# A change to a kernel

A Trainium2 kernel in raw Bass. Each change is traced through the code before it is run; then its result is given, and at the end why.

## The kernel

This version passes the check below. Parts that the changes do not touch are left out, as marked.

~~~python
from contextlib import ExitStack
import concourse.bass as bass
from concourse import mybir
ALU = mybir.AluOpType
ACT = mybir.ActivationFunctionType
AX = mybir.AxisListType.X
F32 = mybir.dt.float32
BF16 = mybir.dt.bfloat16
I32 = mybir.dt.int32
P = 128
NODES = 125
BIG = float(2.0 ** 100)
NO_SCORE = -float(2.0 ** 97)
PAD_DST = 30000
PAD_LO = 200
KT = 4
GE = KT * P
def ds(start, n):
    return bass.ds(start, n)
def loop(eng, lo, hi, step=1):
    return eng.bass.Fori(lo, hi, step, engines=(eng.engine,), hint_back_edge=True)
def wait(eng, sem, value):
    if isinstance(value, int) and value <= 0:
        return
    eng.wait_ge(sem, value)
def wait_pool(pool, tick, sem, value):
    if isinstance(value, int) and value <= 0:
        return
    pool.wait_ge(sem, value)
    pool.sem_inc(tick, 1)
class Chain:
    def __init__(self, eng, sem, tick=None):
        self.eng, self.sem, self.tick, self.base, self.n = eng, sem, tick, 0, 0
    def __call__(self, ins):
        self.n += 1
        ins.then_inc(self.sem, 1)
        self.eng.wait_ge(self.sem, self.base + self.n)
    def mark(self, ins):
        self.n += 1
        ins.then_inc(self.sem, 1)
    def sync(self):
        self.eng.wait_ge(self.sem, self.base + self.n)
    def loop(self, hi, step, per, body):
        assert hi % step == 0
        before = self.base + self.n
        with loop(self.eng, 0, hi - step + 1, step) as i0:
            self.base, self.n = i0 * per + before, 0
            body(i0, step)
            self.eng.sem_inc(self.tick, 1)
            assert self.n == per * step, (self.n, per)
        self.base, self.n = before + hi * per, 0
BLOCK_BACK = 4
def blocks_from(eng, table, i0, n, top):
    _, v = eng.bass.values_load_multi_w_load_instructions(
        table[0:1, ds(i0 + BLOCK_LEAD - BLOCK_BACK, n + BLOCK_BACK)], engines=(eng.engine,), min_val=0, max_val=top,
        skip_runtime_bounds_check_because="the table is held below the number of blocks")
    return v
BLOCK_LEAD = 8
LAG = 3
UNROLL = 8
def pipelined(eng, n, body, table=None, top=0, link=None):
    def steps(i0, count, flags):
        v = blocks_from(eng, table, i0, UNROLL if count == UNROLL else 0, top) if table is not None else None
        for u in range(count):
            body(i0 + u, u, flags(u), (lambda d, u=u: v[BLOCK_BACK + u - d]))
    steps(0, UNROLL, lambda u: (True, u >= 1, u >= 2, u >= 3))
    before = link.base + link.n if link else 0
    with loop(eng, UNROLL, n - UNROLL + 1, UNROLL) as i0:
        if link:
            link.base, link.n = (i0 - UNROLL) * PER_GROUP + before, 0
        steps(i0, UNROLL, lambda u: (True,) * 4)
        assert not link or link.n == PER_GROUP * UNROLL, link.n
    if link:
        link.base, link.n = (n - UNROLL) * PER_GROUP + before, 0
    steps(n, LAG, lambda u: (False, u < 1, u < 2, True))
PER_GROUP = 8
def gnn_kernel(nc, x, src, dst, typ, relT, fc_w, fc_b, w_ih, w_hh, h_col, h_mat, b_ih, b_hh, out):
    N, C = x.shape
    E = src.shape[0]
# ... lines 80 to 90 stand in the diff
    MIN_ROUNDS = -(-(-(-E // GE)) // UNROLL)
    NGD = -(-(-(-E // GE)) // 8) * 8
    GP = NGD // 4
    GLAST = E // GE
    TD = NGD * KT
    W = 128
    ONE, SC = C, C + 1
    FLAT = C * C
    KC = FLAT // P
    RC = 3 * FLAT // 512
    PC = KC // 4
    RING = 4
    K_HIST = 2 * (RC // 3)
    HISTS = (TD - 8) // (2 * RC - K_HIST) // 8 * 8
    AB = 2 * NB + 2
    with ExitStack() as ctx:
        def sb(name, shape, dt=F32):
# ... lines 108 to 114 stand in the diff
        iota_f = sb("iota_f", [P, 512])
        iota_b = sb("iota_b", [P, 256], BF16)
        ident_f = sb("ident_f", [P, P])
        ident_b = sb("ident_b", [P, P], BF16)
        x0 = sb("x0", [P, NB, C])
        p12 = sb("p12", [P, 2 * R])
        group_block = sb("group_block", [P, BLOCK_LEAD + NG], I32)
        n_extra = sb("n_extra", [P, 1], I32)
        window0 = sb("window0", [P, NGD], I32)
        n_sweeps = sb("n_sweeps", [P, 1], I32)
        rel_dst = sb("rel_dst", [P, NGD, KT])
        src_cols = sb("src_cols", [P, NGD, KT], I32)
        dis = sb("dis", [P, NB])
        weight = sb("weight", [P, C])
        const_rdy = sem("const_rdy")
        rec_e = sb("rec_e", [P, T1, 4], I32)
        rec = rec_e[0:PS, 0:ES, :]
        row = sb("row", [PS, ES], I32)
        stage_row = sb("stage_row", [PS, 2, 16], I32)
        stage_rec = sb("stage_rec", [PS, 2, 16, 4], I32)
        tick = sem("tick")
        staged = [sem(f"staged{h}") for h in range(2)]
        scattered = [sem(f"scattered{h}") for h in range(2)]
        def stage_scatter(sp, b, h):
            wait(sp, scattered[h], b * 256)
            t0 = b * 32 + h * 16
            sp.dma_start(stage_row[:, h, :], row[:, ds(t0, 16)]).then_inc(staged[h], 16)
            sp.dma_start(stage_rec[:, h].rearrange("p t f -> p (t f)"),
                         rec[:, ds(t0, 16), :].rearrange("p t f -> p (t f)")).then_inc(staged[h], 16)
        def scatter(pool, b, h):
# ... lines 145 to 151 stand in the diff
                return ph.enter_context(nc.sbuf_tensor(name, shape, dt))
            def ps1(name, shape, dt=F32):
                return ph.enter_context(nc.psum_tensor(name, shape, dt))
            def sem1(name):
                return ph.enter_context(nc.semaphore(name))
            iota_i = sb1("iota_i", [P, 512], I32)
            part_i = sb1("part_i", [P, 1], I32)
            part_f = sb1("part_f", [P, 1])
            tri = sb1("tri", [P, P])
            ones = sb1("ones", [P, P])
            idx_i = sb1("idx_i", [PS, 3, ES], I32)
            blk_b = sb1("blk_b", [PS, ES], BF16)
            one_b = sb1("one_b", [PS, ES], BF16)
            mask_b = sb1("mask_b", [PS, ES], BF16)
            mask_2 = sb1("mask_2", [PS, 2, max(b - a for a, b in zip(CUTS, CUTS[1:]))], BF16)
            cum = sb1("cum", [PS, 2, mask_2.shape[2]])
            buf_b = sb1("buf_b", [P, max(ES, TD)])
# ... lines 169 to 175 stand in the diff
            n_groups_i = sb1("n_groups_i", [P, NB], I32)
            n_groups = sb1("n_groups", [P, NB])
            end_group = sb1("end_group", [P, NB])
            gb = sb1("gb", [P, NG])
            blank = sb1("blank", [P, 32, 4], I32)
            grp_dst = sb1("grp_dst", [GP, 4, GE], I32)
            grp_src = sb1("grp_src", [GP, 4, GE], I32)
            grp_f = sb1("grp_f", [GP, 4, GE])
            grp_hi = sb1("grp_hi", [GP, 4, GE])
            lowest = sb1("lowest", [GP, 4])
            highest = sb1("highest", [GP, 4])
# ... lines 187 to 193 stand in the diff
            lo_hot = sb1("lo_hot", [P, 8, P], BF16)
            hi_hot = sb1("hi_hot", [P, 8, 64], BF16)
            h_sb = sb1("h_sb", [P, KC])
            ring = sb1("ring", [P, RING, 4, 512])
            gate_row = sb1("gate_row", [1, 2, 512])
            ps_small = ps1("ps_small", [P, 2, 256])
            ps_t = ps1("ps_t", [P, 2, 512])
            ps_gate = ps1("ps_gate", [1, 2, 512])
            ps_deg = ps1("ps_deg", [P, 512])
            iota_rdy, idx_ld, grp_ld, h_ld, x_ld = map(sem1, ("iota_rdy", "idx_ld", "grp_ld", "h_ld", "x_ld"))
            dv, blank_rdy, blank_st, grp_set = map(sem1, ("dv", "blank_rdy", "blank_st", "grp_set"))
            cnt_rdy, pre_rdy, row_rdy, rec_rdy = map(sem1, ("cnt_rdy", "pre_rdy", "row_rdy", "rec_rdy"))
            grp_rdy, tp_rdy, tp_used, lim_rdy, lim_t = map(sem1, ("grp_rdy", "tp_rdy", "tp_used", "lim_rdy", "lim_t"))
            piece_ld = [sem1(f"piece_ld{i}") for i in range(RING)]
# ... lines 208 to 222 stand in the diff
                        n = min(GP, GLAST - c * GP)
                        sp.dma_start(t[0:n, c, :], v[c * GP * GE:(c * GP + n) * GE].rearrange("(p e) -> p e", e=GE)
                                     ).then_inc(grp_ld, 16)
                    n = E - GLAST * GE
                    sp.dma_start(t[GLAST - 3 * GP:GLAST - 3 * GP + 1, 3, 0:n],
                                 v[GLAST * GE:E].rearrange("(p e) -> p e", p=1)).then_inc(grp_ld, 16)
                sp.dma_start(h_sb[:], h_col).then_inc(h_ld, 16)
                for start, end, c in parts:
                    sp.wait_ge(row_rdy, c + 1)
                    if c == 0:
                        sp.wait_ge(rec_rdy, 3)
                        for h in range(2):
                            stage_scatter(sp, 0, h)
                    with loop(sp, max(1, start // 32), end // 32) as b:
                        for h in range(2):
                            stage_scatter(sp, b, h)
            @block.gpsimd
# ... lines 240 to 245 stand in the diff
                pool.wait_ge(rec_rdy, 3)
                pool.wait_ge(blank_st, 16)
                for h in range(2):
                    scatter(pool, 0, h)
                for start, end, c in parts:
                    pool.wait_ge(row_rdy, c + 1)
                    with loop(pool, max(1, start // 32), end // 32) as b:
                        for h in range(2):
                            scatter(pool, b, h)
            @block.scalar
            def _(act):
                act.wait_ge(blank_rdy, 2)
                act.dma_start(rec_d.rearrange("(p t) f -> p t f", p=P).rearrange("p (a b) f -> p a (b f)", b=32),
                              blank[:].rearrange("p b f -> p (b f)").unsqueeze(1).broadcast_to([P, T1 // 32, 128])
# ... lines 260 to 270 stand in the diff
                def evacuate(k, s):
                    act.wait_ge(piece_used, (k + 1) * PC)
                    act.activation(gate_row[:, s, :], ps_gate[:, s, :], ACT.Copy).then_inc(gate_cp, 1)
                    act.wait_ge(gate_cp, k + 1)
                    act.dma_start(gate_d[ds(k, 1), :], gate_row[:, s, :]).then_inc(gate_st[s], 16)
                def pieces(k, w, n):
                    for pc in range(PC):
                        wait(act, piece_used, k * PC + pc - RING + 1)
                        act.dma_start(ring[:, pc % RING].rearrange("p q c -> p (q c)"),
                                      w[ds(n, 1), pc].rearrange("a p q c -> (a p) (q c)")).then_inc(piece_ld[pc % RING], 16)
                def stream(k, w, n, s):
                    pieces(k, w, n)
                    if isinstance(k, int) and k == 0:
                        return
                    if not isinstance(k, int) or k > 2:
                        act.wait_ge(gate_st[s], (k - 1 - s) * 8)
                    evacuate(k - 1, s)
                for k in range(4):
                    stream(k, w_ih, k, (k - 1) % 2)
                with loop(act, 4, RC - 1, 2) as k:
                    for u in range(2):
                        stream(k + u, w_ih, k + u, (u - 1) % 2)
                with loop(act, 0, RC - 1, 2) as n:
                    for u in range(2):
                        stream(n + (u + RC), w_hh, n + u, (u - 1) % 2)
                act.wait_ge(gate_st[1], (RC - 1) * 16)
                evacuate(2 * RC - 1, 1)
                for s in range(2):
                    act.wait_ge(gate_st[s], RC * 16)
                act.wait_ge(x_ld, 17)
            @block.tensor
            def _(pe):
                pe.wait_ge(const_rdy, 1)
                pe.wait_ge(cnt_rdy, 1)
                pe.matmul(ps_small[0:PS, 0, 0:NB], lhsT=tri[0:PS, 0:PS], rhs=counts[:], start=True, stop=True)
                pe.matmul(ps_small[:, 1, 0:NB], lhsT=ones[0:PS, :], rhs=counts[:], start=True, stop=True
                          ).then_inc(pre_rdy, 1)
                for i in range(2 * 4 * KT):
                    v, c, k = i // (4 * KT), i // KT % 4, i % KT
                    pe.wait_ge(grp_rdy, v + 1)
                    wait(pe, tp_used, i - 1)
                    pe.transpose(ps_t[:, i % 2, 0:GP], grp_f[:, c, k * P:(k + 1) * P] if v == 0 else
                                 grp_hi[:, c, k * P:(k + 1) * P], ident_f[0:GP, 0:GP]).then_inc(tp_rdy, 1)
                pe.wait_ge(h_ld, 16)
                def chunk(k, s, tile=None):
                    for pc in range(PC):
                        pe.wait_ge(piece_ld[pc % RING], k * (PC // RING * 16) + (pc // RING + 1) * 16)
                        if pc == 0:
                            wait(pe, gate_cp, k - 1)
                        for q in range(4):
                            kc = pc * 4 + q
                            mm = pe.matmul(ps_gate[:, s, :], lhsT=h_sb[:, kc:kc + 1], rhs=ring[:, pc % RING, q, :],
                                           start=(kc == 0), stop=(kc == KC - 1))
                            if q == 3:
                                mm.then_inc(piece_used, 1)
                            if tile is not None:
                                for j in range(kc * HISTS // KC, (kc + 1) * HISTS // KC):
                                    count(tile + j, j % 8)
                def count(i, j, first=False, last=False):
                    pe.wait_ge(hot_rdy, i + 1)
                    pe.matmul(ps_deg[:, 0:NB], lhsT=lo_hot[:, j, :], rhs=hi_hot[:, j, 0:NB], start=first,
                              stop=last, skip_group_check=True).then_inc(hot_used, 1)
                for s in range(2):
                    chunk(s, s)
                with loop(pe, 2, K_HIST - 1, 2) as k0:
                    for s in range(2):
                        chunk(k0 + s, s)
                pe.wait_ge(lim_rdy, 1)
                for c in range(4):
                    pe.transpose(ps_t[:, 0, c * GP:(c + 1) * GP], lowest[:, c:c + 1].broadcast_to([GP, P]),
                                 ident_f[0:GP, 0:GP])
                pe.transpose(ps_t[:, 1, 0:GP], span[:].broadcast_to([GP, P]), ident_f[0:GP, 0:GP]).then_inc(lim_t, 1)
                for j in range(8):
                    count(j, j, first=(j == 0))
                with loop(pe, K_HIST, 2 * RC - 1, 2) as k0:
                    for s in range(2):
                        chunk(k0 + s, s, (k0 - K_HIST) * HISTS + 8 + s * HISTS)
                done = 8 + (2 * RC - K_HIST) * HISTS
                with loop(pe, done, TD - 15, 8) as t0:
                    for j in range(8):
                        count(t0 + j, j)
                for j in range(8):
                    count(TD - 8 + j, j, last=(j == 7))
            @block.vector
            def _(dve):
                link = Chain(dve, dv, dtick1)
# ... lines 357 to 385 stand in the diff
                    for b in range(n):
                        link(dve.scalar_tensor_tensor(
# ... lines 388 to 394 stand in the diff
                dve.wait_ge(pre_rdy, 1)
                link(dve.tensor_scalar(tot[:], ps_small[:, 1, 0:NB], float(GE - 1), None, ALU.add))
                link(dve.tensor_copy(n_groups_i[:], tot[:]))
                link(dve.tensor_scalar(n_groups_i[:], n_groups_i[:], 9, None, ALU.logical_shift_right))
                link(dve.tensor_copy(n_groups[:], n_groups_i[:]))
                link(dve.tensor_tensor_scan(end_group[:], ones[:, 0:NB], n_groups[:], 0.0, ALU.mult, ALU.add))
                link(dve.tensor_tensor(base[:], end_group[0:PS], n_groups[0:PS], ALU.subtract))
                link(dve.scalar_tensor_tensor(out=base[:], in0=base[:], scalar=float(GE), in1=ps_small[0:PS, 0, 0:NB],
                                              op0=ALU.mult, op1=ALU.add))
                def place(b0, n):
                    def mask(b):
                        link.mark(dve.tensor_scalar(mask_2[:, b % 2, 0:w], blk_b[:, t], iota_f[0:PS, ds(b0 + b, 1)], None,
                                                    ALU.is_equal))
                    def add():
                        link.mark(dve.tensor_tensor(pos[:, t], pos[:, t], cum[:, (b - 1) % 2, 0:w], ALU.add))
                    mask(0)
                    for b in range(n):
                        for_b = base[:, ds(b0 + b, 1)]
                        link.sync()
                        link.mark(dve.tensor_tensor_scan(cum[:, b % 2, 0:w], one_b[:, t], mask_2[:, b % 2, 0:w], for_b,
                                                         ALU.mult, ALU.add))
                        if b:
                            add()
                        if b + 1 < n:
                            mask(b + 1)
                        link.sync()
                        link(dve.tensor_scalar(for_b, cum[:, b % 2, w - 1:w], 1.0, None, ALU.mult))
                        link.mark(dve.tensor_tensor(cum[:, b % 2, 0:w], cum[:, b % 2, 0:w], mask_2[:, b % 2, 0:w], ALU.mult))
                    b = n
                    link.sync()
                    add()
                    link.sync()
                for c, (start, end) in enumerate(zip(CUTS, CUTS[1:])):
                    t, w = slice(start, end), end - start
                    link.loop(NB, 10, 5, place)
                    link(dve.tensor_scalar(row[:, t], pos[:, t], -1.0, None, ALU.add))
                    if c == 0:
                        dve.wait_ge(rec_rdy, 3)
                    link.mark(dve.tensor_scalar(idx_i[:, 0, t], row[:, t], P - 1, None, ALU.bitwise_and))
                    link(dve.tensor_scalar(idx_i[:, 1, t], row[:, t], 7, None, ALU.logical_shift_right))
                    dve.scalar_tensor_tensor(out=row[:, t], in0=idx_i[:, 0, t], scalar=float(T1), in1=idx_i[:, 1, t],
                                             op0=ALU.mult, op1=ALU.add).then_inc(row_rdy, 1)
                    if c == 0:
                        dve.wait_ge(grp_ld, 160)
                        link(dve.tensor_copy(grp_f[:], grp_dst[:]))
                        dve.sem_inc(grp_rdy, 1)
                        link(dve.tensor_copy(grp_hi[:], grp_src[:]))
                        dve.sem_inc(grp_rdy, 1)
                        for i in range(2 * 4 * KT):
                            v, q, k = i // (4 * KT), i // KT % 4, i % KT
                            dve.wait_ge(tp_rdy, i + 1)
                            to = (dst_t, src_cols)[v]
                            dve.tensor_copy(to[:, q * GP:(q + 1) * GP, k], ps_t[:, i % 2, 0:GP]).then_inc(tp_used, 1)
                def group(b0, n):
                    for b in range(n):
                        link(dve.scalar_tensor_tensor(out=gb[:], in0=iota_f[:, 0:NG], scalar=end_group[:, ds(b0 + b, 1)],
                                                      in1=gb[:], op0=ALU.is_ge, op1=ALU.add))
                link.loop(NB, 10, 1, group)
                link.mark(dve.memset(group_block[:, 0:BLOCK_LEAD], 0))
                link(dve.tensor_scalar(group_block[:, BLOCK_LEAD:], gb[:], float(NB - 1), None, ALU.min))
                link(dve.tensor_scalar(sw_f[:], end_group[:, NB - 1:NB], float(UNROLL - 1), None, ALU.add))
                link(dve.tensor_copy(n_extra[:], sw_f[:]))
                link(dve.tensor_scalar(n_extra[:], n_extra[:], 3, None, ALU.logical_shift_right))
                link(dve.tensor_copy(sw_f[:], n_extra[:]))
                link(dve.tensor_scalar(n_extra[:], sw_f[:], -float(MIN_ROUNDS), None, ALU.add))
                block_of(grp_dst[:], grp_dst[:])
                link(dve.tensor_copy(grp_hi[:], grp_dst[:]))
                link(dve.tensor_reduce(lowest[:], grp_hi[:], AX, ALU.min))
                link(dve.scalar_tensor_tensor(out=grp_f[:], in0=grp_hi[:], scalar=float(NB), in1=grp_hi[:],
                                              op0=ALU.is_lt, op1=ALU.mult))
                link(dve.tensor_reduce(highest[:], grp_f[:], AX, ALU.max))
                link(dve.tensor_scalar(lowest[:], lowest[:], float(NB - 1), None, ALU.min))
                link(dve.tensor_tensor(highest[:], highest[:], lowest[:], ALU.subtract))
                link(dve.tensor_reduce(span[:], highest[:], AX, ALU.max))
                dve.sem_inc(lim_rdy, 1)
                block_of(dst_ti[:], dst_t[:])
                link(dve.tensor_copy(hi_t, dst_ti[:].rearrange("p g k -> p (g k)")))
                link(dve.scalar_tensor_tensor(out=lo_t, in0=hi_t, scalar=-float(NODES),
                                              in1=dst_t[:].rearrange("p g k -> p (g k)"), op0=ALU.mult, op1=ALU.add))
                def hots(t, j):
                    wait(dve, hot_used, t - 7)
                    dve.tensor_scalar(lo_hot[:, j, :], iota_b[:, 0:P], lo_t[:, ds(t, 1)], None, ALU.is_equal)
                    dve.tensor_scalar(hi_hot[:, j, :], iota_b[:, 0:64], hi_t[:, ds(t, 1)], None, ALU.is_equal
# ... lines 478 to 480 left out
                with loop(dve, 8, TD - 7, 8) as t0:
# ... lines 482 to 484 left out
                link.mark(dve.tensor_copy(win_f[:], ps_t[:, 0, 0:NGD]))
                link.mark(dve.tensor_copy(window0[:], ps_t[:, 0, 0:NGD]))
# ... lines 487 to 490 left out
                link(dve.tensor_scalar(n_sweeps[:], sw_f[:], 1.0, None, ALU.add))
                link(dve.scalar_tensor_tensor(out=rel_dst[:], in0=win_f[:].unsqueeze(2).broadcast_to([P, NGD, KT]),
                                              scalar=-float(NODES), in1=dst_t[:], op0=ALU.mult, op1=ALU.add))
                dve.wait_ge(hot_used, TD)
                link(dve.tensor_scalar(deg[:], ps_deg[:, 0:NB], 1.0, None, ALU.add))
                link(dve.tensor_copy(dis[:], deg[:]))
        tab = sb("tab", [P, NB, W])
        lo_e = sb("lo_e", [P, T1])
        typ_e = sb("typ_e", [P, T1])
        dst_e = sb("dst_e", [P, T1], I32)
# ... lines 501 to 573 left out
        with ExitStack() as ph:
# ... lines 575 to 594 left out
            def _(sp):
                with loop(sp, HIDDEN // 32, ES // 32) as b:
# ... lines 597 to 599 left out
            def _(pool):
                with loop(pool, HIDDEN // 32, ES // 32) as b:
                    for h in range(2):
                        scatter(pool, b, h)
                for h in range(2):
                    pool.wait_ge(scattered[h], ES // 32 * 256)
# ... lines 606 to 613 left out
            def _(dve):
# ... lines 615 to 622 left out
                link.mark(dve.tensor_copy(p12[0:C, 0:R], ps_p[0:C, 0, 0:R]))
                link.mark(dve.tensor_copy(p12[0:C, R:2 * R], ps_p[0:C, 1, 0:R]))
                link.mark(dve.tensor_copy(p12[C:C + 1, R:2 * R], ps_p[C:C + 1, 2, 0:R]))
# ... lines 626 to 630 left out
                link(dve.tensor_tensor(g_sb[:], g_sb[:], b_sb[:], ALU.add))
                dve.tensor_tensor(rz[:], g_sb[:, 0, 0:2, :], g_sb[:, 1, 0:2, :], ALU.add).then_inc(s_rdy, 1)
                dve.wait_ge(rz_rdy, 1)
                link(dve.tensor_tensor(nn[:], rz[:, 0, :], g_sb[:, 1, 2, :], ALU.mult))
                dve.tensor_tensor(nn[:], nn[:], g_sb[:, 0, 2, :], ALU.add).then_inc(n_rdy, 1)
                dve.wait_ge(t_rdy, 1)
                link(dve.tensor_tensor(tmp[:], h0[:], nn[:], ALU.subtract))
                link(dve.tensor_tensor(tmp[:], tmp[:], rz[:, 1, :], ALU.mult))
                link(dve.memset(weight[:], 0.0))
                link(dve.tensor_tensor(weight[0:C, :], tmp[:], nn[:], ALU.add))
# ... lines 641 to 659 left out
        with ExitStack() as ph:
# ... lines 661 to 663 left out
            def _(sp):
                sp.dma_start(rec_e[:].rearrange("p t f -> p (t f)"), rec_d.rearrange("(p t) f -> p (t f)", p=P)
# ... lines 666 to 677 left out
        def finish(dve, step, n, lo, hi):
# ... lines 679 to 683 left out
            step(dve.tensor_tensor(sq, sq, wide(inv), ALU.mult))
            step(dve.tensor_tensor(emb, emb, sq, ALU.add))
            step(dve.tensor_tensor(sq, emb, emb, ALU.mult))
            step(dve.tensor_reduce(inv[:, lo:hi], sq, AX, ALU.add))
# ... lines 688 to 690 left out
            step(dve.tensor_tensor(emb, emb, wide(inv), ALU.mult))
# ... lines 692 to 694 left out
        for hop in range(2):
            with ExitStack() as ph:
# ... lines 697 to 726 left out
                stage_idx = sbh("stage_idx", [P, 2, 16], I32)
# ... lines 728 to 757 left out
                with nc.Block() as block:
# ... lines 759 to 771 left out
                    def _(pool):
                        def half(it, h):
# ... lines 774 to 776 left out
                            for g in range(4):
                                if g:
                                    wait_pool(pool, tick, summed, g0 + g - 7)
                                for k in range(KT):
                                    j = g * KT + k
                                    pool.indirect_dma_start(
                                        out=rows[:, h * 4 + g, k, :], out_offset=None, in_=tab_d[hop],
                                        in_offset=bass.IndirectOffsetOnAxis(ap=stage_idx[:, h, j:j + 1], axis=0)
# ... lines 785 to 872 left out
                    def _(dve):
                        link = Chain(dve, dvh)
                        def body(i, u, stages, block_of):
                            z, a, b, c = stages
                            if b:
# ... lines 878 to 883 left out
                                link.mark(dve.tensor_tensor_reduce(masked[:, p, :], lower[:, p, :], ps_s[:, p, :], 1.0,
                                                                   -3e38, ALU.add, ALU.max, m_group[:, p:p + 1]))
                            def one_hot(k, last=False):
                                if z:
                                    ins = dve.tensor_scalar(hot[:, u % 2, k, :], iota_b[:, 0:P],
                                                            lo_e[:, ds(i * KT + k, 1)], None, ALU.is_equal)
# ... lines 890 to 895 left out
                            if b:
                                link.sync()
                                link.mark(dve.tensor_tensor(m_new[:, p:p + 1], m_run[:, ds(bb, 1)], m_group[:, p:p + 1],
                                                            ALU.max))
                            one_hot(2)
                            if b:
# ... lines 902 to 904 left out
                                dve.tensor_scalar(m_neg[:, p:p + 1], m_group[:, p:p + 1], -1.0, None, ALU.mult
                                                  ).then_inc(masked_rdy, 1)
                            one_hot(3, last=True)
                            if b:
                                wait(dve, masked_rdy, g + 1)
                                link.mark(dve.tensor_scalar(m_run[:, ds(bb, 1)], m_new[:, p:p + 1], 1.0, None, ALU.mult))
                            if a:
                                g, q = i - 1, (u - 1) % 2
                                wait(dve, x_rdy, g + 1)
                                for k in range(KT):
                                    ins = dve.scalar_tensor_tensor(
                                        out=picked[:, k, :], in0=iota_f[:, 0:R], scalar=typ_e[:, ds(g * KT + k, 1)],
                                        in1=ps_x[:, q, k * R:(k + 1) * R], op0=ALU.is_equal, op1=ALU.mult,
                                        accum_out=s_raw[:, q, k:k + 1])
                                    link.mark(ins)
                                wait(dve, s_spread, g - 1)
                                link.sync()
                                dve.scalar_tensor_tensor(out=score[:, q, :], in0=s_raw[:, q, :], scalar=0.2,
                                                         in1=s_raw[:, q, :], op0=ALU.mult, op1=ALU.max
                                                         ).then_inc(score_rdy, 1)
                            if c:
# ... lines 926 to 929 left out
                                link(dve.tensor_scalar(kept[:, q, :], sums_of, alpha[:, q, 0:1], None, ALU.mult))
                                dve.scalar_tensor_tensor(out=sums_of, in0=ps_g[:, q, 0:C + 1], scalar=alpha[:, q, 1:2],
                                                         in1=kept[:, q, :], op0=ALU.mult, op1=ALU.add
# ... lines 933 to 937 left out
        with ExitStack() as ph:
# ... lines 939 to 951 left out
            stage_idx = sbl("stage_src", [P, 2, 16], I32)
            near = sbl("near", [P, 2, KT, 2 * NODES])
            var_rdy, sd_rdy = seml("var_rdy"), seml("sd_rdy")
            def layernorm(dve, link, n, lo=0, hi=NB):
                def wide(v):
                    return v[:, lo:hi].unsqueeze(2).broadcast_to([P, hi - lo, C])
                link(dve.tensor_reduce(mean[:, lo:hi], x0[:, lo:hi], AX, ALU.add))
                link(dve.tensor_scalar(mean[:, lo:hi], mean[:, lo:hi], 1.0 / C, None, ALU.mult))
                link(dve.tensor_tensor(cen[:, lo:hi], x0[:, lo:hi], wide(mean), ALU.subtract))
                link(dve.tensor_tensor(ssq[:, lo:hi], cen[:, lo:hi], cen[:, lo:hi], ALU.mult))
                link(dve.tensor_reduce(var[:, lo:hi], ssq[:, lo:hi], AX, ALU.add))
                dve.tensor_scalar(var[:, lo:hi], var[:, lo:hi], 1.0 / C, 1e-5, ALU.mult, ALU.add).then_inc(var_rdy, 1)
                dve.wait_ge(sd_rdy, n)
                link(dve.reciprocal(var[:, lo:hi], var[:, lo:hi]))
                link(dve.tensor_tensor(x0[:, lo:hi], cen[:, lo:hi], wide(var), ALU.mult))
# ... lines 967 to 969 left out
            with ExitStack() as st:
                x_rdy, y_rdy, y_st, dvy = map(seml, ("x_rdy", "y_rdy", "y_st", "dvy"))
                times_w = Project(st, "y", x0, weight, C, C, x_rdy)
                with nc.Block() as block:
                    @block.vector
                    def _(dve):
                        link = Chain(dve, dvy)
                        left = iter(range(len(cuts4)))
                        def take_next():
                            i = next(left, None)
                            if i is not None:
                                times_w.take(dve, lambda lo, hi, ps: dve.tensor_tensor(
                                    y[:, lo:hi, :], ps, dis[:, lo:hi].unsqueeze(2).broadcast_to([P, hi - lo, C]), ALU.mult), i)
# ... lines 983 to 989 left out
                        for n, (lo, hi) in enumerate(halves):
                            finish(dve, weave(2) if n else link, 3 + n, lo, hi)
                            step = weave(len(cuts4) // 2 - 3) if n else link
                            step(dve.tensor_tensor(x0[:, lo:hi], x0[:, lo:hi], tab[:, lo:hi, 0:C], ALU.add))
# ... lines 994 to 1021 left out
            with nc.Block() as block:
# ... lines 1023 to 1037 left out
                def _(pool):
                    sweeps = pool.value_load(n_sweeps[0:1, 0:1], min_val=1, max_val=NB // 2 + 1)
                    with loop(pool, 0, sweeps) as w:
                        with loop(pool, 0, NGD // 8) as it:
                            for h in range(2):
# ... lines 1043 to 1045 left out
                                for g in range(4):
                                    if g:
                                        wait_pool(pool, tick, summed, f0 + g - 3 + AHEAD)
                                    for k in range(KT):
                                        j = g * KT + k
                                        pool.indirect_dma_start(
                                            out=rows[:, g, k, :], out_offset=None, in_=y_d,
                                            in_offset=bass.IndirectOffsetOnAxis(ap=stage_idx[:, h, j:j + 1], axis=0)
# ... lines 1054 to 1072 left out
                def _(dve):
# ... lines 1074 to 1076 left out
                    def windows(i, f, u):
                        dve.wait_ge(summed, f - 1 + AHEAD)
                        for k in range(KT):
                            ins = dve.tensor_scalar(near[:, u % 2, k, :], iota_f[:, 0:2 * NODES], rel_dst[:, ds(i, 1), k],
                                                    None, ALU.is_equal)
                        ins.then_inc(near_rdy, 1)
                    def add(i, f, w, u):
# ... lines 1084 to 1087 left out
                        dve.tensor_tensor(t, t, ps_g[0:NODES, u % 2, 0:2 * C].rearrange("p (j c) -> p j c", j=2), ALU.add).then_inc(added, 1)
                    with loop(dve, 0, sweeps) as w:
                        f0 = w * NGD
                        windows(0, f0, 0)
                        for u in range(1, 4):
                            windows(u, f0 + u, u)
                            add(u - 1, f0 + u - 1, w, u - 1)
                        with loop(dve, 4, NGD - 3, 4) as i0:
                            for u in range(4):
                                windows(i0 + u, f0 + i0 + u, u)
                                add(i0 + u - 1, f0 + i0 + (u - 1), w, u - 1)
                        add(NGD - 1, f0 + NGD - 1, w, 3)
                        dve.tensor_scalar(rel_dst[:], rel_dst[:], -2.0 * NODES, None, ALU.add).then_inc(dvl, 1)
                        dve.wait_ge(dvl, w + 1)
                        dve.sem_inc(dtick_l, 1)
                    link.base = sweeps
                    for n, (lo, hi) in enumerate(halves):
                        v = y[:, lo:hi]
                        link(dve.tensor_tensor(v, v, total[:, lo:hi, :], ALU.add))
                        link(dve.tensor_tensor(v, v, dis[:, lo:hi].unsqueeze(2).broadcast_to([P, hi - lo, C]), ALU.mult))
                        link(dve.scalar_tensor_tensor(out=x0[:, lo:hi], in0=v, scalar=0.0, in1=x0[:, lo:hi],
                                                      op0=ALU.max, op1=ALU.add))
# ... lines 1110 to 1115 left out
def kernel(**inputs):
# ... lines 1117 to 1133 left out
    args = [nc.dram_tensor(k, v.shape, mybir.dt.from_np(v.dtype), kind="ExternalInput").ap() for k, v in arrays.items()]
    out = nc.dram_tensor("out", a["x"].shape, F32, kind="ExternalOutput").ap()
# ... lines 1136 to 1138 left out
~~~

## The check

Each version is built for the chip and then run in the instruction-level simulator with its race detector on. The run must end, and the outputs must be finite and agree with the reference within bounds. A version can fail by a data race, a semaphore race, a deadlock, NaN or inf, wrong values, a read of memory that it has not written, or a refusal by the build. The simulator fills memory that was never written with NaN and refuses most reads of bytes that still belong to an earlier tile. The race detector takes semaphore waits and drains, with what follows from them, as order. Queue order serves between TensorE's matmuls and transposes, except in the row-tile case below; on another engine it does not order a compute instruction's write after an earlier compute instruction's read, whatever the distance. It also counts as data races, when nothing orders them, two engines on one PSUM bank and 32-partition quadrant, reads included; two matmuls from different row tiles of one tiling mode into one bank and quadrant; and two Pool instructions in which different Q7 cores both read or both write the same 16 partitions, the cores being counted from each operand's start partition. A wait on an engine's compute instruction covers its earlier compute instructions. Most reads of SBUF or PSUM bytes last written under another tensor's name are refused, padding included.

## Change 1, to the kernel above

~~~diff
--- before.py
+++ after.py
@@ -80,11 +80,14 @@
     R = relT.shape[1]
     NB = N // NODES
     assert NB * NODES == N and NODES <= P and NB % 10 == 0 and NB <= 64
-    PS = 125
-    ES = E // PS
-    CUTS = [0, ES * 2 // 25, ES * 6 // 25, ES * 11 // 25, ES * 18 // 25, ES]
-    HIDDEN = ES * 23 // 25
-    assert PS * ES == E and all(c % 32 == 0 for c in CUTS + [HIDDEN])
+    PS = P
+    UNITS = -(-E // (PS * 32))
+    ES = UNITS * 32
+    FULL = E // ES
+    REST = E - FULL * ES
+    assert FULL == PS - 1 and 0 < REST < ES
+    CUTS = [32 * (UNITS * c // 25) for c in (0, 2, 6, 11, 18, 25)]
+    HIDDEN = 32 * (UNITS * 23 // 25)
     NG0 = -(-(E + NB * (GE - 1)) // GE)
     NG = -(-NG0 // 8) * 8
     T1 = NG * KT
@@ -108,7 +111,8 @@
             return ctx.enter_context(nc.sbuf_tensor(name, shape, dt))
         def sem(name):
             return ctx.enter_context(nc.semaphore(name))
-        rec_d = nc.dram_tensor("rec_d", (P * T1, 4), I32).ap()
+        rec_all = nc.dram_tensor("rec_d", (P * T1 + ES, 4), I32).ap()
+        rec_d = rec_all[0:P * T1]
         tab_d = [nc.dram_tensor(f"tab{h}_d", (N, W), F32).ap() for h in range(2)]
         y_d = nc.dram_tensor("y_d", (N, C), F32).ap()
         gate_d = nc.dram_tensor("gate_d", (2 * RC, 512), F32).ap()
@@ -145,7 +149,7 @@
             wait_pool(pool, tick, staged[h], b * 32 + 32)
             for j in range(16):
                 pool.indirect_dma_start(
-                    out=rec_d, out_offset=bass.IndirectOffsetOnAxis(ap=stage_row[:, h, j:j + 1], axis=0),
+                    out=rec_all, out_offset=bass.IndirectOffsetOnAxis(ap=stage_row[:, h, j:j + 1], axis=0),
                     in_=stage_rec[:, h, j, :], in_offset=None).then_inc(scattered[h], 16)
         with ExitStack() as ph:
             def sb1(name, shape, dt=F32):
@@ -169,7 +173,7 @@
             pos = buf_b[0:PS, 0:ES]
             counts = sb1("counts", [PS, NB])
             junk_b = cum[:].rearrange("p a b -> p (a b)").bitcast(BF16)[:, 0:ES]
-            half_off = sb1("half_off", [P, NB])
+            half_off = sb1("half_off", [P, NB + 1])
             sides = sb1("sides", [PS, NB + 1])
             base = sb1("base", [PS, NB])
             tot = sb1("tot", [P, NB])
@@ -187,7 +191,9 @@
             span = sb1("span", [GP, 1])
             dst_t = sb1("dst_t", [P, NGD, KT])
             dst_ti = sb1("dst_ti", [P, NGD, KT], I32)
-            lo_t, hi_t = sb1("lo_t", [P, TD])[:], buf_b[:, 0:TD]
+            lo_b = sb1("lo_b", [P, max(ES, TD)])
+            lo_t, hi_t = lo_b[:, 0:TD], buf_b[:, 0:TD]
+            spare_i = lo_b[:, 0:ES].bitcast(I32)
             win_f = sb1("win_f", [P, NGD])
             sw_f = sb1("sw_f", [P, 1])
             deg = sb1("deg", [P, NB])
@@ -208,15 +214,20 @@
             piece_used, gate_cp = sem1("piece_used"), sem1("gate_cp")
             gate_st = [sem1(f"gate_st{i}") for i in range(2)]
             dtick1 = sem1("dtick1")
-            blk_rdy, side_rdy = sem1("blk_rdy"), sem1("side_rdy")
+            blk_rdy, side_rdy, pad_set = sem1("blk_rdy"), sem1("side_rdy"), sem1("pad_set")
             BY_DVE = NB // 10 // 2 * 10
             hot_rdy, hot_used = sem1("hot_rdy"), sem1("hot_used")
+            SPANS = ((0, FULL // 16 * 16), (FULL // 16 * 16, FULL))
+            IDX_LD = 3 * 16 * (len(SPANS) + 1)
             parts = [(a, min(b, HIDDEN), c) for c, (a, b) in enumerate(zip(CUTS, CUTS[1:]))]
             block = ph.enter_context(nc.Block())
             @block.sync
             def _(sp):
+                sp.wait_ge(pad_set, 1)
                 for i, v in enumerate((src, dst, typ)):
-                    sp.dma_start(idx_i[:, i, :], v.rearrange("(p t) -> p t", p=PS)).then_inc(idx_ld, 16)
+                    for a, b in SPANS:
+                        sp.dma_start(idx_i[a:b, i, :], v[a * ES:b * ES].rearrange("(p t) -> p t", t=ES)).then_inc(idx_ld, 16)
+                    sp.dma_start(idx_i[FULL:PS, i, 0:REST], v[FULL * ES:E].rearrange("(p t) -> p t", p=1)).then_inc(idx_ld, 16)
                 sp.wait_ge(grp_set, 2)
                 for v, t in ((dst, grp_dst), (src, grp_src)):
                     for c in range(4):
@@ -240,6 +251,7 @@
             def _(pool):
                 pool.iota(iota_i[:], pattern=[[1, 512]], base=0, channel_multiplier=0).then_inc(iota_rdy, 1)
                 pool.iota(part_i[:], pattern=[[0, 1]], base=0, channel_multiplier=1).then_inc(iota_rdy, 1)
+                pool.iota(spare_i, pattern=[[P, ES]], base=(T1 + 1) * P, channel_multiplier=0).then_inc(iota_rdy, 1)
                 pool.memset(grp_dst[:], PAD_DST).then_inc(grp_set, 1)
                 pool.memset(grp_src[:], 0).then_inc(grp_set, 1)
                 pool.wait_ge(row_rdy, 1)
@@ -260,11 +272,11 @@
                               ).then_inc(blank_st, 16)
                 act.wait_ge(x_ld, 1)
                 act.dma_start(x0[0:NODES], x.rearrange("(b p) c -> p b c", p=NODES)).then_inc(x_ld, 16)
-                act.wait_ge(idx_ld, 48)
+                act.wait_ge(idx_ld, IDX_LD)
                 act.activation(rec[:, :, 1], idx_i[:, 1, :], ACT.Copy).then_inc(rec_rdy, 1)
                 act.activation(rec[:, :, 2], idx_i[:, 2, :], ACT.Copy).then_inc(rec_rdy, 1)
                 act.wait_ge(blk_rdy, 1)
-                for b in range(BY_DVE, NB):
+                for b in range(BY_DVE, NB + 1):
                     act.activation(junk_b, blk_b[:], ACT.Sign, bias=half_off[0:PS, b:b + 1],
                                    accum_out=sides[:, b:b + 1]).then_inc(side_rdy, 1)
                     act.wait_ge(side_rdy, b + 1 - BY_DVE)
@@ -357,29 +369,30 @@
                 def block_of(to, nodes):
                     link(dve.tensor_scalar(to, nodes, 2.0 ** 14 / NODES, 64.0, ALU.mult, ALU.add))
                     link(dve.tensor_scalar(to, to, 14, None, ALU.logical_shift_right))
+                dve.memset(idx_i[PS - 32:PS, :, REST:ES], N).then_inc(pad_set, 1)
                 dve.memset(ones[:], 1.0)
                 dve.memset(one_b[:], 1.0)
-                dve.memset(pos, 0.0)
                 dve.memset(gb[:], 0.0)
                 link.mark(dve.memset(blank[:], 0))
                 link.sync()
                 dve.memset(blank[:, :, 0], PAD_LO).then_inc(blank_rdy, 2)
                 dve.memset(x0[:], 0.0).then_inc(x_ld, 1)
                 link(dve.memset(rec[:, :, 3], 0))
-                dve.wait_ge(iota_rdy, 2)
+                dve.wait_ge(iota_rdy, 3)
                 dve.tensor_copy(iota_b[:], iota_i[:, 0:256])
                 dve.tensor_copy(iota_f[:], iota_i[:])
                 link(dve.tensor_copy(part_f[:], part_i[:]))
                 link.mark(dve.tensor_scalar(ident_f[:], iota_f[:, 0:P], part_f[:], None, ALU.is_equal))
                 link.mark(dve.tensor_scalar(ident_b[:], iota_f[:, 0:P], part_f[:], None, ALU.is_equal))
-                link.mark(dve.tensor_scalar(half_off[:], iota_f[:, 0:NB], -1.0, 0.5, ALU.mult, ALU.add))
-                link.mark(dve.memset(sides[:, NB:NB + 1], -float(ES)))
+                link.mark(dve.tensor_scalar(half_off[:], iota_f[:, 0:NB + 1], -1.0, 0.5, ALU.mult, ALU.add))
                 link(dve.tensor_scalar(tri[:], iota_f[:, 0:P], part_f[:], None, ALU.is_gt))
                 dve.sem_inc(const_rdy, 1)
-                dve.wait_ge(idx_ld, 48)
+                dve.wait_ge(idx_ld, IDX_LD)
                 block_of(row[:], idx_i[:, 0, :])
                 link(dve.tensor_copy(blk_b[:], row[:]))
                 dve.sem_inc(blk_rdy, 1)
+                link(dve.scalar_tensor_tensor(out=pos, in0=blk_b[:], scalar=float(NB), in1=spare_i,
+                                              op0=ALU.is_equal, op1=ALU.mult))
                 dve.scalar_tensor_tensor(out=rec[:, :, 0], in0=row[:], scalar=-float(NODES), in1=idx_i[:, 0, :],
                                          op0=ALU.mult, op1=ALU.add).then_inc(rec_rdy, 1)
                 def count(b0, n):
@@ -388,7 +401,7 @@
                             out=mask_b[:], in0=blk_b[:], scalar=iota_f[0:PS, ds(b0 + b, 1)], in1=one_b[:],
                             op0=ALU.is_equal, op1=ALU.mult, accum_out=counts[:, ds(b0 + b, 1)]))
                 link.loop(BY_DVE, 10, 1, count)
-                dve.wait_ge(side_rdy, NB - BY_DVE)
+                dve.wait_ge(side_rdy, NB + 1 - BY_DVE)
                 link(dve.tensor_tensor(counts[:, BY_DVE:NB], sides[:, BY_DVE:NB], sides[:, BY_DVE + 1:NB + 1], ALU.subtract))
                 link(dve.tensor_scalar(counts[:, BY_DVE:NB], counts[:, BY_DVE:NB], 0.5, None, ALU.mult))
                 dve.sem_inc(cnt_rdy, 1)
~~~

### Trace

1. Hunks in order:
- Constants: `PS = P`, `UNITS`, `ES`, `FULL`, `REST`, two asserts, `CUTS`, `HIDDEN`.
- DRAM: `rec_all` gains `ES` rows; `rec_d` is its first `P * T1` rows.
- `scatter` now targets `rec_all`.
- `half_off` gets `NB + 1` columns.
- `lo_b` replaces the `lo_t` tensor; `spare_i` is its I32 view.
- New semaphore `pad_set`, plus `SPANS` and `IDX_LD`; SP loads are split in three per array.
- Pool gains a third iota, into `spare_i`.
- ACT waits on `IDX_LD` and runs one more Sign pass.
- DVE pads `idx_i`, drops `memset(pos)` and the `sides` memset, waits `iota_rdy` 3, writes `pos` from `spare_i`, and waits one more on `side_rdy`.

2. Which E? The old code needs E = 125*ES with `all(c % 32 == 0 ...)`, so ES is a multiple of 800. GP = NGD/4 must be at most 128, which leaves E = 100000 or 200000. For 200000: UNITS = ceil(48.83) = 49, ES = 1568, FULL = 127, REST = 200000 - 199136 = 864; both asserts hold. For 100000: UNITS = 25, ES = 800, FULL = 125, and the assert would stop the build. The shape line is not printed. An assert naming `PS - 1` fits 200000, which is used below, with NGD = 392, GP = 98, TD = 1568. The other size stays a small residual risk.

3. Cuts: 49*c//25 gives 0, 3, 11, 21, 35, 49, so CUTS = 0, 96, 352, 672, 1120, 1568 and HIDDEN = 32*45 = 1440. Scatter blocks run b = 0 by hand, then 1..2, 3..10, 11..20, 21..34, 35..44, and 45..48 in the later phase. The last wait is `ES // 32 * 256` = 49*256. Each half posts 16 DMAs of 16, which is 256 per block, so the counts meet. The largest width is 448, so `cum` holds 896 fp32, or 1792 bf16, and `junk_b` of 1568 fits.

4. Is the pad ordered against the loads? `dve.memset(idx_i[PS - 32:PS, :, REST:ES], N)` covers partitions 96..127 and is DVE's first operation, with no wait before it. SP starts with `sp.wait_ge(pad_set, 1)`, then overwrites rows 112..126 in full and row 127 in columns 0..863. The partition 96..111 bytes are rewritten by span (0,112). What remains is row 127, columns 864..1567, equal to N. The write-write order follows from the semaphore. There is no cycle, since DVE reaches the memset unconditionally. A start at partition 96 with 32 partitions of int32 is an ordinary operand.

5. Load count: per array two spans plus one tail, 16 each, is 48; three arrays give 144. `IDX_LD = 3 * 16 * (len(SPANS) + 1)` = 144. The Trainium skill's DMA page warns that an intermediate value of a shared semaphore proves nothing; both waiters here wait for the total of every DMA on `idx_ld`, so all data has landed. A 15-partition DMA still adds 16.

6. Is `spare_i` written before it is read? Pool's third iota increments `iota_rdy`; DVE waits 3 before the constants, well ahead of the `pos` operation. The tensor is the same `lo_b`, so the name matches. ES = 1568 = TD, so the view is exactly the tensor. The later `lo_t` write comes after the linked `pos` read, so the write after read is closed by that link. Pool's instructions all start at partition 0, so the cores map alike.

7. Pad values: `block_of` of N = 125*NB gives (16384*NB + 64) >> 14 = NB, exact in bf16 for at most 64. `pos` = (blk == NB) * ((T1+1)*128 + 128t). NG is about 432 and T1 about 1728, so the peak is near 422,000, below 2^24. Then row - 1 ends in 127 low bits, idx1 = T1 + t, and row = 127*T1 + T1 + t = 128*T1 + t. The maximum is P*T1 + 1567, inside `P * T1 + ES`. Each t appears once, in partition 127 only, so no two writes share a row. Other elements get 0, as the removed memset gave, and every byte of `pos` is written.

8. Does `place` disturb pads? Masks run over blocks 0..NB-1, none of which match NB, so `cum * mask` adds 0. The `pos` write uses `link(...)`, which waits before the first `add`. Its inputs are bf16 and int32 in SBUF with output fp32, all starting in quadrant 0; the Vector page says elements are converted to fp32.

9. Counts: ACT loops b = BY_DVE..NB, giving NB + 1 - BY_DVE increments; DVE waits that number. Bias column NB exists in the widened `half_off`, written before `blk_rdy`. `sides[:, NB]` is now -ES + 2*(pads), so block NB-1's difference excludes pads. The old memset's column is written by this pass instead, before the subtraction. The ACT pass waits on its own increment each time, so `junk_b` reuse is ordered; DVE writes `cum` only after the full `side_rdy`.

10. Width changes: `tri[0:PS, 0:PS]` and `ones[0:PS, :]` are full 128; `rec` is 1568 of T1 columns; `stage_row` and `stage_rec` have 128 partitions, fully loaded. ACT copies the pad dst and typ, which are initialised to N. `idx_i` overwrites still wait for `rec_rdy` 3, two from ACT and one from DVE.

11. Blank fill covers `rec_d` and scatter waits `blank_st`; the final load reads `rec_d` only, so the unwritten spare rows are never read. Space falls: `idx_i`, `rec`-side buffers and `buf_b` shrink from 1600 to 1568 columns, and `half_off` grows 4 bytes. Lines 597 to 599 are left out and may use ES; nothing printed conflicts with that.

12. Weighing: no fault was found. The riskiest new access is the out-of-range scatter index for pads, closed by `rec_all` having `P * T1 + ES` rows. The residual risk is the unprinted E against the assert. The forecast is a pass.

Verdict before the run: it passes the check (chance of passing: 86 in 100).

### Result

The version passed the check. It also gave the right result on a Trainium2 chip.

## Why change 1 passed

A near version was refused by the build:

~~~text
AssertionError: ran out of SBUF while allocating tensor gate_row (dt.float32[1, 2, 512]); need 4096B, have 1376B (base=227968, top=229344)
  line 1148, in kernel: gnn_kernel(nc, *args, out)
  line 203, in gnn_kernel: gate_row = sb1("gate_row", [1, 2, 512])
  line 156, in sb1: return ph.enter_context(nc.sbuf_tensor(name, shape, dt))
~~~

From that version to this one:

~~~diff
--- before.py
+++ after.py
@@ -161,5 +161,4 @@
             iota_i = sb1("iota_i", [P, 512], I32)
             part_i = sb1("part_i", [P, 1], I32)
-            spare_i = sb1("spare_i", [P, ES], I32)
             part_f = sb1("part_f", [P, 1])
             tri = sb1("tri", [P, P])
@@ -193,5 +192,7 @@
             dst_t = sb1("dst_t", [P, NGD, KT])
             dst_ti = sb1("dst_ti", [P, NGD, KT], I32)
-            lo_t, hi_t = sb1("lo_t", [P, TD])[:], buf_b[:, 0:TD]
+            lo_b = sb1("lo_b", [P, max(ES, TD)])
+            lo_t, hi_t = lo_b[:, 0:TD], buf_b[:, 0:TD]
+            spare_i = lo_b[:, 0:ES].bitcast(I32)
             win_f = sb1("win_f", [P, NGD])
             sw_f = sb1("sw_f", [P, 1])
@@ -251,5 +252,5 @@
                 pool.iota(iota_i[:], pattern=[[1, 512]], base=0, channel_multiplier=0).then_inc(iota_rdy, 1)
                 pool.iota(part_i[:], pattern=[[0, 1]], base=0, channel_multiplier=1).then_inc(iota_rdy, 1)
-                pool.iota(spare_i[:], pattern=[[P, ES]], base=(T1 + 1) * P, channel_multiplier=0).then_inc(iota_rdy, 1)
+                pool.iota(spare_i, pattern=[[P, ES]], base=(T1 + 1) * P, channel_multiplier=0).then_inc(iota_rdy, 1)
                 pool.memset(grp_dst[:], PAD_DST).then_inc(grp_set, 1)
                 pool.memset(grp_src[:], 0).then_inc(grp_set, 1)
@@ -391,5 +392,5 @@
                 link(dve.tensor_copy(blk_b[:], row[:]))
                 dve.sem_inc(blk_rdy, 1)
-                link(dve.scalar_tensor_tensor(out=pos, in0=blk_b[:], scalar=float(NB), in1=spare_i[:],
+                link(dve.scalar_tensor_tensor(out=pos, in0=blk_b[:], scalar=float(NB), in1=spare_i,
                                               op0=ALU.is_equal, op1=ALU.mult))
                 dve.scalar_tensor_tensor(out=rec[:, :, 0], in0=row[:], scalar=-float(NODES), in1=idx_i[:, 0, :],
~~~

The change most easily breaks on SBUF space. `pos` now needs an int32 pattern `[P, ES]`, and the first phase is nearly full. The printed sizes and asserts leave E = 200000, so ES = 1568 and TD = 1568; a separate `spare_i` costs 6272 bytes per partition.

The near version allocated `sb1("spare_i", [P, ES], I32)`. Its message says `gate_row`, the last `sb1` tensor, needs 4096 bytes and has 1376, a shortfall of 2720.

This version makes `spare_i = lo_b[:, 0:ES].bitcast(I32)`. `lo_b` has max(ES, TD) = 1568 columns, no larger than the old `lo_t`. With 6272 bytes back, 7648 are free before `gate_row` and 3552 after it. The rule is the allocator's capacity, stated by the message.

Sharing is safe because the lifetimes do not meet. Pool's iota raises `iota_rdy`; `dve.wait_ge(iota_rdy, 3)` precedes the read; the read is inside `link(...)`, which waits for completion; `lo_t` is written only later, also by DVE. Both views belong to `lo_b`, so no other tensor's bytes are read.

The pads also hold: each distinct t in partition 127 goes to row `P*T1 + t`, inside `rec_all`.

The trace in hindsight. The forecast was right. Step 6 decided the aliasing: the wait for 3, the linked read and ES = TD = 1568. Step 11 closed space by direction only, with no byte total, though the near run shows about 3552 bytes remain.

Step 11 is false in "rec-side buffers": `rec_e` is `[P, T1, 4]` and the stage tensors have 16 columns, so they do not shrink. What shrinks is `idx_i`, `row`, `blk_b`, `one_b`, `mask_b` and `buf_b`, 832 bytes in all.

The result settles step 2's doubt: E = 100000 would give FULL = 125 and fail the assert. Step 7's "about 432" for NG guesses NB, which is not printed. Step 11 also rested on left-out lines 597 to 599. Steps 1 and 2 speak of two asserts; the diff adds one, `assert FULL == PS - 1 and 0 < REST < ES`, with two conditions.

To carry over. When a change adds a full-width scratch tensor to a nearly full SBUF phase, add up the bytes through the last allocation. If it is instead a view of a tensor used later, check that a waited-for read ends before that tensor's first write.
